# A change to a kernel

A Trainium2 kernel in Tile. Each change is traced through the code before it is run; then its result is given, and at the end why.

## The inputs

The reference program's inputs, by name, type and shape:

~~~text
x: float32 [8, 56, 56, 192]
L0_conv_p_w: float32 [576, 192]
L0_conv_p_b: float32 [576]
L0_conv_q_w: float32 [576, 192]
L0_conv_q_b: float32 [576]
L0_conv_v_w: float32 [576, 192]
L0_conv_v_b: float32 [576]
L0_conv_o_w: float32 [192, 576]
L0_conv_o_b: float32 [192]
L0_conv_slope: float32 [1, 576]
L0_conv_t1_w0: float32 [32, 1]
L0_conv_t1_b0: float32 [32]
L0_conv_t1_ws: float32 [3, 32, 32]
L0_conv_t1_bs: float32 [3, 32]
L0_conv_t1_wo: float32 [576, 32]
L0_conv_t1_bo: float32 [576]
L0_conv_t2_w0: float32 [32, 1]
L0_conv_t2_b0: float32 [32]
L0_conv_t2_ws: float32 [3, 32, 32]
L0_conv_t2_bs: float32 [3, 32]
L0_conv_t2_wo: float32 [576, 32]
L0_conv_t2_bo: float32 [576]
L1_conv_p_w: float32 [576, 192]
L1_conv_p_b: float32 [576]
L1_conv_q_w: float32 [576, 192]
L1_conv_q_b: float32 [576]
L1_conv_v_w: float32 [576, 192]
L1_conv_v_b: float32 [576]
L1_conv_o_w: float32 [192, 576]
L1_conv_o_b: float32 [192]
L1_conv_slope: float32 [1, 576]
L1_conv_t1_w0: float32 [32, 1]
L1_conv_t1_b0: float32 [32]
L1_conv_t1_ws: float32 [3, 32, 32]
L1_conv_t1_bs: float32 [3, 32]
L1_conv_t1_wo: float32 [576, 32]
L1_conv_t1_bo: float32 [576]
L1_conv_t2_w0: float32 [32, 1]
L1_conv_t2_b0: float32 [32]
L1_conv_t2_ws: float32 [3, 32, 32]
L1_conv_t2_bs: float32 [3, 32]
L1_conv_t2_wo: float32 [576, 32]
L1_conv_t2_bo: float32 [576]
L2_conv_dw_kernel: float32 [7, 7, 1, 192]
L2_conv_dw_bias: float32 [192]
L2_conv_ln_gamma: float32 [192]
L2_conv_ln_beta: float32 [192]
L2_conv_w0: float32 [192, 768]
L2_conv_b0: float32 [768]
L2_conv_w1: float32 [768, 192]
L2_conv_b1: float32 [192]
L2_conv_gamma: float32 [192]
L3_conv_Wq: float32 [192, 192]
L3_conv_Wk: float32 [192, 192]
L3_conv_Wv: float32 [192, 192]
L3_conv_Wfc: float32 [192, 192]
L3_conv_bfc: float32 [192]
L3_conv_pos_embedding: float32 [13, 13]
~~~

## The kernel

This version passes the check below. Parts that the changes do not touch are left out, as marked.

~~~python
import math
from contextlib import ExitStack
import numpy as np
import concourse.bacc as bacc
import concourse.bass as bass
import concourse.tile as tile
from concourse import mybir
from concourse.bass_utils import run_bass_kernel_spmd
from concourse.masks import make_identity
F32 = mybir.dt.float32
AF = mybir.ActivationFunctionType
ALU = mybir.AluOpType
AX = mybir.AxisListType
PSUM = bass.MemoryType.PSUM
DRAM = bass.MemoryType.DRAM
B, H, W, C = 8, 56, 56, 192
T = H * W
HALF = [slice(0, 64), slice(64, 128)]
CH = 96
TT = 448
NT = T // TT
D1 = 576
DC = 64
GN_EPS = 1e-5
def view(ap, offset, dims):
    return bass.AP(ap.tensor, ap.offset + offset, [ap.ap[0], *dims])
def chunked(ap):
    return ap.rearrange("(k p) t -> p k t", p=CH)
class Net:
    def __init__(self, ctx, tc, dram, inputs):
        self.tc, self.nc, self.dram, self.inp = tc, tc.nc, dram, inputs
        nc = self.nc
        self.const = ctx.enter_context(tc.tile_pool(name="const", bufs=1))
        self.ident = self.const.tile([128, 128], F32, name="ident")
        make_identity(nc, self.ident)
        self.pmat = self.const.tile([128, 6, 128], F32, name="pmat")
        nc.sync.dma_start(self.pmat, inputs["pmat"])
        self.gneps = self.const.tile([128, 1], F32, name="gneps")
        nc.gpsimd.memset(self.gneps, GN_EPS)
    def gn_apply(self, out, x, gn, b, k):
        self.nc.vector.tensor_scalar(
            out, x, gn[:, k, b, 0:1], gn[:, k, b, 1:2], ALU.mult, ALU.add
        )
    def pair_gn_tile(self, name):
        return self.const.tile([128, B // 2, 3, 2], F32, name=name)
    def pair_gn_finish(self, pool, st, gn, j):
        nc = self.nc
        mv = pool.tile([128, 3, 2], F32, name="gn_mv", bufs=2)
# ... lines 49 to 63 left out
        mean = pool.tile([128, 3], F32, name="gn_mean", bufs=2)
        nc.vector.tensor_copy(mean, grouped(mv[:, :, 0]))
        dev = pool.tile([128, 3], F32, name="gn_dev", bufs=2)
# ... lines 67 to 69 left out
        std = pool.tile([128, 3], F32, name="gn_std", bufs=2)
        nc.scalar.activation(std, grouped(dev), AF.Sqrt, bias=self.gneps)
        nc.vector.reciprocal(gn[:, j, :, 0], std)
        nc.vector.scalar_tensor_tensor(
            gn[:, j, :, 1], mean, -1.0, gn[:, j, :, 0], ALU.mult, ALU.mult
        )
    def load_pair(self, to, xs, j, tok):
        self.nc.sync.dma_start(to, xs[j, :, :, tok].rearrange("k p t -> p k t"))
    def store_pair(self, xs, j, tok, of):
        self.nc.gpsimd.dma_start(xs[j, :, :, tok].rearrange("k p t -> p k t"), of)
    def store_samples(self, xs, j, tok, of):
        for s in range(2):
            self.nc.gpsimd.dma_start(xs[j + 4 * s, 0:128, tok], of[:, s, :])
            self.nc.gpsimd.dma_start(xs[j + 4 * s, 128:C, tok], of[HALF[s], 2, :])
    def decay_tables(self, L, p, tables):
        nc, inp = self.nc, self.inp
        tv = p.tile([32, 111], F32, name="tv", bufs=1)
        nc.sync.dma_start(tv, inp["tvec"])
        pows = []
        for c in range(5):
            m = min(128, D1 - 128 * c)
            sl = p.tile([128, 1], F32, name="sl")
            nc.sync.dma_start(sl[:m], inp[f"{L}_slope"][128 * c : 128 * c + m, :])
            nc.vector.tensor_scalar(sl[:m], sl[:m], 0.0, 1.0, ALU.max, ALU.min)
            nc.vector.tensor_scalar(sl[:m], sl[:m], 1.0 - 0.95, 0.95, ALU.mult, ALU.add)
            pw = p.tile([128, 64], F32, name="pw", bufs=5)
            nc.gpsimd.memset(pw[:m, 0:1], 1.0)
            n = 1
            while n < 64:
# ... lines 99 to 102 left out
                if n < 64:
                    sq = p.tile([128, 1], F32, name="sl")
                    nc.vector.tensor_mul(sq[:m], sl[:m], sl[:m])
                    sl = sq
            pows.append(pw)
        for d in range(2):
            t = f"{L}_t{d + 1}"
            w0 = p.tile([32, 2], F32, name="w0")
            nc.sync.dma_start(w0[:, 0:1], inp[f"{t}_w0"])
            nc.sync.dma_start(w0[:, 1:2], inp[f"{t}_b0"])
            ws = p.tile([32, 3, 32], F32, name="ws")
            nc.sync.dma_start(ws, inp[f"{t}_ws"])
            bs = p.tile([32, 3], F32, name="bs")
            nc.sync.dma_start(bs, inp[f"{t}_bs"])
            wo = p.tile([32, D1], F32, name="wo")
            nc.sync.dma_start(wo, inp[f"{t}_wo"])
            bo = p.tile([128, 5], F32, name="bo")
            nc.sync.dma_start(bo, inp[f"{t}_bo"])
            h = p.tile([32, 111], F32, name="h")
            nc.vector.tensor_scalar(h, tv, w0[:, 0:1], w0[:, 1:2], ALU.mult, ALU.add)
            nc.vector.tensor_scalar(h, h, 0.0, None, ALU.max)
            for i in range(3):
                hp = self.bank2()[:32, 0, :111]
                nc.tensor.matmul(hp, ws[:, i, :], h, start=True, stop=True)
                h = p.tile([32, 111], F32, name="h")
                nc.vector.tensor_scalar(h, hp, bs[:, i : i + 1], 0.0, ALU.add, ALU.max)
            for c in range(5):
                m = min(128, D1 - 128 * c)
                ap = self.bank2()[:, 0, :111]
                nc.tensor.matmul(
                    ap[:m], wo[:, 128 * c : 128 * c + m], h, start=True, stop=True
                )
                a = p.tile([128, 112], F32, name="a")
                nc.gpsimd.memset(a[:m, 111:112], 0.0)
                back = view(pows[c][:m], 55, [[-1, 55]])
                for lo, hi, dec in ((0, 55, back), (55, 111, pows[c][:m, 0:56])):
                    nc.vector.scalar_tensor_tensor(
                        view(a[:m], 110 - lo, [[-1, hi - lo]]),
                        ap[:m, lo:hi],
                        bo[:m, c : c + 1],
                        dec,
                        ALU.add,
                        ALU.mult,
                    )
                nc.sync.dma_start(tables[d][128 * c : 128 * c + m, :], a[:m])
    def input_stats(self, xs, gn, j0, p):
        nc = self.nc
        for j in (j0, j0 + 1):
            st = self.tp.tile([128, 3, 14, 6], F32, name="st", bufs=2)
            for t in range(NT):
                x = p.tile([128, 3, TT], F32, name="x", bufs=7)
                self.load_pair(x, xs, j, slice(t * TT, (t + 1) * TT))
                for k in range(3):
                    nc.vector.bn_stats(st[:, k, t, :], x[:, k, :])
            self.pair_gn_finish(self.tp, st[:, :, :NT], gn, j)
    def tno_qv(self, L, j0, xs, gn, qv):
        nc, p, inp = self.nc, self.tp, self.inp
        GT = 256
        wb = p.tile([128, 3, 2 * D1], F32, name="wq", bufs=1)
# ... lines 162 to 164 left out
        def load(g):
            t0, n = g * GT, min(GT, T - g * GT)
            x = p.tile([128, 2, 3, GT], F32, name="t6")
            of = xs[j0 : j0 + 2, :, :, t0 : t0 + n].rearrange("j k p t -> p (j k) t")
            nc.sync.dma_start(x[:, :, :, :n].rearrange("p j k t -> p (j k) t"), of)
            return x, t0, n
        def normalize(x, t0, n):
            for j in range(2):
                for k in range(3):
                    nc.scalar.activation(
                        x[:, j, k, :n],
                        x[:, j, k, :n],
                        AF.Identity,
                        bias=gn[:, j0 + j, k, 1:2],
                        scale=gn[:, j0 + j, k, 0:1],
                    )
        def unit(x, s, m, c0, n, z):
            pps = [(c, min(256, n - c), self.bank2()) for c in range(0, n, 256)]
            for part in range(2):
                for c, k, pp in pps:
                    for j in range(2):
                        for b in range(2):
                            rows = HALF[b] if part else slice(0, 128)
                            nc.tensor.matmul(
                                pp[:m, b, 256 * j : 256 * j + k],
                                x[rows, j, 2 if part else b, s : s + m],
                                w[rows, part, c0 + c : c0 + c + k],
                                start=part == 0 and j == 0,
                                stop=part == 1 and j == 1,
                            )
            for c, k, pp in pps:
                nc.vector.tensor_add(
                    z[:m, c : c + k, :],
                    view(pp[:m], 0, [[1, k], [256, 4]]),
                    view(bias[:m], c0 + c, [[1, k], [0, 4]]),
                )
        def multiply(m, n, z, at, c0):
            k = n // 128
            prod = p.tile([128, 4, DC * 4], F32, name="t4", bufs=2)
            half = z[:m, :n, :].rearrange("p (n h c) b -> p n h (c b)", h=2, c=DC)
            nc.vector.tensor_mul(prod[:m, :k], half[:, :, 0], half[:, :, 1])
            n0 = c0 // 128
            nc.sync.dma_start(
                qv[2 * n0 : 2 * n0 + 2 * k, at : at + m, :].rearrange("n t e -> t n e"),
                prod[:m, :k].rearrange("p n (h e) -> p (n h) e", h=2),
            )
        groups = -(-T // GT)
        loaded = [load(0), load(1)]
        normalize(*loaded[0])
        late = None
        for g in range(groups):
            x, t0, n = loaded.pop(0)
            for s in range(0, n, 128):
                m = min(128, n - s)
                for c0 in range(0, 2 * D1, 512):
                    k = min(512, 2 * D1 - c0)
                    z = p.tile([128, 512, 4], F32, name="t8")
                    unit(x, s, m, c0, k, z)
                    nc.scalar.activation(z[:m, :k, :], z[:m, :k, :], AF.Silu)
                    if late is not None:
                        multiply(*late)
                    late = (m, k, z, t0 + s, c0)
                    if c0 == 0 and s == 0 and g + 2 < groups:
                        loaded.append(load(g + 2))
                    if c0 == 512 and s + 128 >= n and g + 1 < groups:
                        normalize(*loaded[0])
                    yield 5.3 * k / 512
        multiply(*late)
    def tno_toeplitz(self, j0, tables, qv, o):
        nc, p = self.nc, self.tz
        PR = H // 2
        NW = 16 * H
        def load(n):
            blk, d = divmod(n, 2)
            q = p.tile([128, PR, 4 * DC], F32, name="q", bufs=2)
            if d == 0:
                for half in range(2):
                    by = qv[2 * blk + half, :T].rearrange("(i r w) e -> r w i e", r=2, w=W)
                    for r in range(2):
                        to = q[64 * r : 64 * r + 56, :].rearrange("p i e -> p (i e)")
                        to = view(to, half * 128, [[256, PR], [1, 128]])
                        nc.sync.dma_start(to, by[r])
            else:
                of = qv[2 * blk : 2 * blk + 2].rearrange("n (h w) e -> (n h) (w e)", w=W)
                nc.sync.dma_start(q.rearrange("p i e -> p (i e)"), of)
            return q
        def matrices(k):
            if k >= NT3:
                return
            blk, a = divmod(k, 3)
            tm, tab = self.tms[k % 3], tables[a // 2]
            for s in range(2):
                n, lo, c = (16, s * NW, 32 * s + 16 * a) if a < 2 else (32, 0, 32 * s)
                src = bass.AP(
                    tab.tensor, tab.offset + (blk * DC + c) * 112, [[1, H], [112, n], [1, H]]
                )
                rows = slice(0, H) if a < 2 else slice(64 * s, 64 * s + H)
                to = tm[rows, lo : lo + n * H].rearrange("p (c w) -> p c w", w=H)
                nc.sync.dma_start(to, src)
            if a < 2:
                nc.gpsimd.tensor_copy(tm[64 : 64 + H, : 2 * NW], tm[0:H, : 2 * NW])
        def along(d, q, ot, g):
            pt = self.bank2()
            for j in range(4):
                c = 4 * g + j
                for s in range(2):
                    for r in range(2):
                        rows = slice(64 * r, 64 * r + 56)
                        if d == 0:
                            tm, at = self.tms[c // 16], s * NW + c % 16 * H
                            x = q[rows, :, (32 * s + c) * 4 : (32 * s + c + 1) * 4]
                        else:
                            tm, at = self.tms[2], c * H
                            x = view(q[rows], (s * PR * 32 + c) * 4, [[128, PR], [1, 4]])
                        nc.tensor.matmul(
                            pt[64 * s : 64 * s + 64, r, j * 112 : (j + 1) * 112],
                            tm[rows, at : at + 64],
                            x,
                            start=True,
                            stop=True,
                        )
            nc.scalar.copy(
                view(ot, 4 * g, [[112 * 32, 2], [32, 112], [1, 4]]),
                view(pt, 0, [[512, 2], [1, 112], [112, 4]]),
            )
        def turned(d, ot, s, r, i0, n):
            pz = self.bank2().rearrange("p k (i q) -> p (k i) q", q=128)
            for i in range(n):
                at = (r * PR + i0 + i) * 128
                nc.tensor.transpose(pz[:, i, :120], ot[:120, at : at + 128], self.ident[:120, :120])
            if d == 0:
                to = view(s, (r + 2 * i0) * W + 55, [[2 * W, n], [T, 2], [-1, W]])
                nc.vector.tensor_copy(to, view(pz, 0, [[128, n], [64, 2], [1, 56]]))
            else:
                to = view(s, r * T + 55 * W + i0, [[-W, H], [PR, 2], [1, n]])
                nc.vector.tensor_add(to, to, view(pz, 0, [[1, 56], [64, 2], [128, n]]))
        NS, NT3 = 2 * (D1 // DC), 3 * (D1 // DC)
        loaded = [load(0), load(1)]
        for k in range(3):
            matrices(k)
        for n in range(NS):
            blk, d = divmod(n, 2)
            q = loaded.pop(0)
            ot = p.tile([128, 2 * PR * 128], F32, name="ot", bufs=1)
            if d == 0:
                s = p.tile([128, 2, T], F32, name="s", bufs=1)
            for g in range(8):
                along(d, q, ot, g)
                if g % 4 == 3:
                    if d == 0:
                        matrices(3 * blk + 3 + g // 4)
                    elif g == 7:
                        matrices(3 * blk + 5)
                    if g == 7 and n + 2 < NS:
                        loaded.append(load(n + 2))
                    yield 3.2
            for u in range(8):
                turned(d, ot, s, u // 4, u % 4 * 7, 7)
                if u == 7 and d == 1:
                    for half in range(2):
                        for b in range(4):
                            part, row = divmod(blk * DC + 32 * half, 128)
                            if part < 4:
                                part += b // 2 * 4
                            else:
                                part, row = 8, row + b // 2 * 64
                            nc.gpsimd.dma_start(
                                o[j0 + b % 2, part, row : row + 32, :],
                                s[32 * b : 32 * b + 32, half, :],
                            )
                if u % 4 == 3:
                    yield 3.2
    def tno_out(self, L, j0, xs, gn, o, ys, gn_next):
        nc, p, inp = self.nc, self.tp, self.inp
        N = 224
        wo = p.tile([128, 2 * D1 + 5 * C + 7], F32, name="wo", bufs=1)
        pw = wo[:, : 2 * D1].rearrange("p (k c) -> p k c", k=2)
        ow = wo[:, 2 * D1 : 2 * D1 + 5 * C].rearrange("p (k c) -> p k c", k=5)
        pb, ob = wo[:, 2 * D1 + 5 * C : -2], wo[:, -2:]
        for to, name in ((pw, "pw"), (ow, "ow"), (pb, "pb"), (ob, "ob")):
            nc.sync.dma_start(to, inp[f"{L}_{name}"])
        def load(j, t):
            tok = slice(t * N, (t + 1) * N)
            x6 = p.tile([128, 2, 3, N], F32, name="t6")
            self.load_pair(x6[:, 0], xs, j, tok)
            s = p.tile([128, 9, N], F32, name="t8")
            nc.sync.dma_start(s, o[j, :, :, tok].rearrange("k p t -> p k t"))
            return x6, s
        def normalize(j, x6):
            for k in range(3):
                nc.vector.tensor_scalar(
                    x6[:, 1, k, :],
                    x6[:, 0, k, :],
                    gn[:, j, k, 0:1],
                    gn[:, j, k, 1:2],
                    ALU.mult,
                    ALU.add,
                )
        def step(now, before, after):
# ... lines 364 to 368 left out
            P = self.bank2()
            po2, rem = P[:, 0, 256 : 256 + N], P[:, 1, 256 : 256 + N]
            mm = nc.tensor.matmul
            if now:
                for c in range(4):
# ... lines 374 to 395 left out
            if before:
                for b in range(2):
                    mm(P[:, b, :N], ow[HALF[b], 4, 0:128], g[HALF[b], 8], start=False, stop=b == 1 and not now)
            if now:
                for b in range(2):
                    mm(rem[HALF[b]], pw[:, 0, 512:D1], xn[:, b], start=not before, stop=False)
            if before:
                for c in range(4):
                    for b in range(2):
                        mm(po2[HALF[b]], ow[:, c, 128:C], g[:, 4 * b + c], start=False, stop=False)
            for b in range(2):
                if now:
                    mm(rem[HALF[b]], pw[HALF[b], 1, 512:D1], xn[HALF[b], 2], start=False, stop=True)
                if before:
                    e = 1 - b
                    mm(po2[HALF[e]], ow[HALF[e], 4, 128:C], g[HALF[e], 8], start=False, stop=True)
            if now:
                for i in range(2):
                    pg = p.tile([128, 2, 2, N], F32, name="t4", bufs=2)
                    for c in range(2):
                        nc.scalar.activation(
                            pg[:, c],
                            view(gs[i], c * 256, [[512, 2], [1, N]]),
                            AF.Silu,
                            bias=pb[:, 2 * i + c : 2 * i + c + 1],
                        )
                    to = view(s, 2 * i * N, [[N, 2], [4 * N, 2], [1, N]])
                    nc.vector.tensor_mul(to, to, pg)
            if after:
                normalize(*after)
            if before:
                j, t, x6, g, st = before
                y = x6[:, 0]
                nc.vector.scalar_tensor_tensor(
                    y[:, 0:2], P[:, :, :N], ob[:, 0:1], y[:, 0:2], ALU.add, ALU.add
                )
                nc.vector.scalar_tensor_tensor(y[:, 2], po2, ob[:, 1:2], y[:, 2], ALU.add, ALU.add)
            if now:
                pg = p.tile([128, N], F32, name="t4", bufs=2)
                nc.scalar.activation(pg, rem, AF.Silu, bias=pb[:, 4:5])
                nc.vector.tensor_mul(s[:, 8], s[:, 8], pg)
            if before:
                for k in range(3):
                    nc.vector.bn_stats(st[:, k, t, :], y[:, k, :])
                self.store_pair(ys, j, slice(t * N, (t + 1) * N), y)
                if t == T // N - 1:
                    self.pair_gn_finish(p, st, gn_next, j)
        tiles = [(j, t) for j in (j0, j0 + 1) for t in range(T // N)]
        before = None
        ahead = load(*tiles[0])
        normalize(j0, ahead[0])
        for n, (j, t) in enumerate(tiles):
            if t == 0:
                st = p.tile([128, 3, T // N, 6], F32, name="st", bufs=2)
            now = (j, t, *ahead, st)
            after = None
            if n + 1 < len(tiles):
                ahead = load(*tiles[n + 1])
                after = tiles[n + 1][0], ahead[0]
            step(now, before, after)
# ... lines 456 to 458 left out
    def tno_layers(self, x0, x1, x2, gn):
        tc, nc = self.tc, self.nc
        LS = ("L0", "L1")
        tables = [
            [self.dram.tile([D1, 112], F32, name=f"{L}_tab{d}") for d in range(2)] for L in LS
        ]
        qvs = {
            (i, j0): self.dram.tile([D1 // 32, 64 * W, 128], F32, name=f"qv{i}{j0}")
            for i in range(2)
            for j0 in (0, 2)
        }
        o = [self.dram.tile([B // 2, 9, 128, T], F32, name=f"{L}_sum") for L in LS]
        x = (x0, x1, x2)
        with ExitStack() as ctx:
            self.tp = ctx.enter_context(tc.tile_pool(name="tp", bufs=3))
            ps = ctx.enter_context(tc.tile_pool(name="tn_ps", bufs=4, space=PSUM))
            self.bank2 = lambda: ps.tile([128, 2, 512], F32, name="bank2")
            Q = lambda i, j0: self.tno_qv(LS[i], j0, x[i], gn[i], qvs[i, j0])
            O = lambda i, j0: self.tno_out(LS[i], j0, x[i], gn[i], o[i], x[i + 1], gn[i + 1])
            TZ = lambda i, j0: self.tno_toeplitz(j0, tables[i], qvs[i, j0], o[i])
            QT, OT, TT_ = 25 * 2.25 * 5.3, 28 * 10.7, 72 * 3.2
            def weave(lane, steps=None, lo=0.04, hi=0.92):
                total, done, given = sum(t for _, t in lane), 0.0, 0.0
                for gen, _ in lane:
                    for dt in gen:
                        done += dt
                        want = (done / total - lo) / (hi - lo) * TT_
                        while steps is not None and given < want:
                            more = next(steps, None)
                            if more is None:
                                break
                            given += more
                for more in steps or ():
                    pass
            none = self.tp.tile([112, 512], F32, name="t4", bufs=2)
            nc.gpsimd.memset(none, 0.0)
            for qv in qvs.values():
                for n in range(D1 // 32):
                    to = qv[n, T:].rearrange("(p k) e -> p (k e)", p=112)
                    nc.gpsimd.dma_start(to, none)
            with tc.tile_pool(name="tab", bufs=2) as tab:
                self.input_stats(x0, gn[0], 0, tab)
                self.decay_tables("L0", tab, tables[0])
                first = Q(0, 0)
                for n in range(20):
                    next(first)
                self.input_stats(x0, gn[0], 2, tab)
                self.decay_tables("L1", tab, tables[1])
                weave([(first, QT)])
            self.tz = ctx.enter_context(tc.tile_pool(name="tz", bufs=1))
            self.tms = []
            for i in range(3):
                tm = self.tz.tile([120, 32 * H + 8], F32, name=f"tm{i}")
                nc.gpsimd.memset(tm, 0.0)
                self.tms.append(tm)
            weave([(Q(0, 2), QT)], TZ(0, 0))
            weave([(O(0, 0), OT), (Q(1, 0), QT)], TZ(0, 2))
            weave([(O(0, 2), OT), (Q(1, 2), QT)], TZ(1, 0))
            weave([(O(1, 0), OT)], TZ(1, 2))
            weave([(O(1, 2), OT)])
    def convnext(self, L, xs, gn, ys, gn_next, gnd):
        nc, tc, inp = self.nc, self.tc, self.inp
        PR = H // 2
        PO = PR + 1
        with ExitStack() as outer:
            p0 = outer.enter_context(tc.tile_pool(name="cn", bufs=1))
            one = lambda name, shape: p0.tile(shape, F32, name=name)
# ... lines 526 to 536 left out
            eps = one("eps", [128, 1])
            nc.gpsimd.memset(eps, 1e-6)
            y = one("y", [112, PO, 2, 2 * C])
            def conv(j0):
                with tc.tile_pool(name="cv", bufs=2) as p, tc.tile_pool(
                    name="cv_ps", bufs=2, space=PSUM
                ) as ps:
                    def tokens(part):
                        n = 1 if part else 2
                        xts = [p.tile([112, PO, DC, 4], F32, name="xt") for i in range(n)]
                        for xt in xts:
                            nc.gpsimd.memset(xt[:, 0], 0.0)
                        for t in range(NT):
                            tok = slice(t * TT, (t + 1) * TT)
                            x = p.tile([128, 4, TT], F32, name="x")
                            for j in range(2):
                                for s in range(2):
                                    if part and s == 0:
                                        nc.sync.dma_start(x[:, j, :], xs[j0 + j, 2, :, tok])
                                    elif not part:
                                        nc.sync.dma_start(x[:, 2 * j + s, :], xs[j0 + j, s, :, tok])
                            for i in range(2 * n):
                                j, k = (i, 2) if part else (i // 2, i % 2)
                                nc.scalar.activation(
                                    x[:, i, :],
                                    x[:, i, :],
                                    AF.Identity,
                                    bias=gn[:, j0 + j, k, 1:2],
                                    scale=gn[:, j0 + j, k, 0:1],
                                )
                            for i in range(0, 4, 2):
                                pt = ps.tile([112, 2, 512], F32, name="pt")
                                for r in range(2):
                                    for k in range(2 * n):
                                        nc.tensor.transpose(
                                            pt[:, r, k * 128 : (k + 1) * 128],
                                            x[:, k, (i + r) * 112 : (i + r + 1) * 112],
                                            self.ident,
                                        )
                                for k, xt in enumerate(xts):
                                    to = xt[:, 4 * t + i + 1 : 4 * t + i + 3]
                                    of = view(pt, 64 * k, [[512, 2], [1, DC], [64 * n, 4]])
                                    if k:
                                        nc.scalar.copy(to, of)
                                    else:
                                        nc.vector.tensor_copy(to, of)
                        return xts
                    def block(c0, xt):
                        for g in range(0, DC, 8):
                            pc = ps.tile([112, 8, 128], F32, name="pc")
                            for i in range(8):
                                c = c0 + g + i
                                if i % 4 == 0:
                                    cm = p.tile([128, 4, 4, 112], F32, name="cm", bufs=4)
# ... lines 591 to 593 left out
                                for n, k in enumerate((1, 2, 0, 3)):
                                    m0, m1 = 2 if k == 0 else 0, min(PO, PR + 2 - k)
                                    nc.tensor.matmul(
                                        pc[:, i, 4 * m0 : 4 * m1],
                                        cm[:112, i % 4, k, :],
                                        xt[:, m0 - 1 + k : m1 - 1 + k, g + i, :],
                                        start=n == 0 and i % 4 == 0,
                                        stop=n == 3 and i % 4 == 3,
                                    )
                            c = c0 + g
                            gap, at = (64, c) if c >= 128 else (256, c)
                            nc.vector.tensor_add(
                                view(y, at, [[2 * C, 2 * PO], [gap, 2], [1, 8]]),
                                view(pc, 0, [[2, 2 * PO], [1, 2], [128, 8]]),
                                view(dwb, c, [[0, 2 * PO], [0, 2], [1, 8]]),
                            )
                    xa = tokens(0)
# ... lines 611 to 614 left out
            def mlp(j0):
                with tc.tile_pool(name="ml", bufs=2) as p, tc.tile_pool(
                    name="ml_ps", bufs=1, space=PSUM
                ) as ps:
                    self.bank2 = lambda: ps.tile([128, TT], F32, name="pp", bufs=4)[:, None, :]
                    mv = p.tile([112, PO, 4, 2], F32, name="mv", bufs=1)
                    rstd = p.tile([112, PO, 4], F32, name="rstd", bufs=1)
                    ych = y.rearrange("p m j c -> p m (j c)")
                    def stats(m0, m1):
                        for m in range(m0, m1):
                            for b in range(4):
                                st = p.tile([112, 6], F32, name="ln_st", bufs=4)
                                nc.vector.bn_stats(st, ych[:, m, b * C : (b + 1) * C])
                                nc.vector.bn_aggr(mv[:, m, b, :], st)
                        nc.scalar.activation(
                            rstd[:, m0:m1, :], mv[:, m0:m1, :, 1], AF.Sqrt, bias=eps[:112]
                        )
                        nc.vector.reciprocal(rstd[:, m0:m1, :], rstd[:, m0:m1, :])
                    def normalize(m):
                        for b in range(4):
                            v = ych[:, m, b * C : (b + 1) * C]
                            nc.vector.tensor_scalar(
                                v, v, mv[:, m, b, 0:1], rstd[:, m, b : b + 1], ALU.subtract, ALU.mult
                            )
                    def channels(t, j):
                        z = p.tile([128, 3, TT], F32, name="z")
                        for k in range(3):
                            pz = ps.tile([128, 512], F32, name="pz")
                            at = slice(128 * k, 128 * k + 128)
                            for i in range(4):
                                nc.tensor.transpose(
# ... lines 646 to 650 left out
                            if t == 0:
                                pz = ps.tile([128, 512], F32, name="pz")
# ... lines 653 to 655 left out
                    Z = (0, 2, 1)
                    def expand(t, j, z):
                        h = p.tile([128, 2, 6, TT], F32, name="h")
                        for n in range(3):
                            flip = n % 2
                            cs = (2 * n, 2 * n + 1)
                            phs = {(c, s): ps.tile([128, TT], F32, name="pp", bufs=4) for c in cs for s in range(2)}
# ... lines 663 to 677 left out
                    def pieces(t):
                        return [(0, (8 * t - 1) * W, TT)] if t else [(0, 55 * W, W), (W, 0, TT - W)]
                    def contract(t, j, h, st):
                        x = p.tile([128, 3, TT], F32, name="x")
                        for to, at, n in pieces(t):
                            self.load_pair(x[:, :, to : to + n], xs, j, slice(at, at + n))
                        po = [ps.tile([128, TT], F32, name=f"po{k}") for k in range(3)]
# ... lines 685 to 694 left out
                        o = p.tile([128, 3, TT], F32, name="o")
# ... lines 696 to 713 left out
                    sts = [p.tile([128, 3, NT, 6], F32, name=f"st{j}", bufs=1) for j in range(2)]
# ... lines 715 to 730 left out
    def attention(self, L, xs, gnd, ys, vd):
        nc, tc, inp = self.nc, self.tc, self.inp
        HT = T // 8
        ST = HT // 4
        HR = HT * 6
        WR = 49
        NG = 3
        with tc.tile_pool(name="at", bufs=2) as p, tc.tile_pool(
            name="at_ps", bufs=4, space=PSUM
        ) as ps:
            one = lambda name, shape: p.tile(shape, F32, name=name, bufs=1)
            bank2 = lambda: ps.tile([128, 2, 512], F32, name="bank2")
# ... lines 743 to 763 left out
            NE = 5
# ... lines 765 to 770 left out
            def project(b, hh):
                raw = p.tile([CH, 2, 4, 7, W], F32, name="raw", bufs=3)
# ... lines 773 to 780 left out
                xr = p.tile([CH, 2, 4 * 7, W], F32, name="xr", bufs=1)
# ... lines 782 to 793 left out
                v = p.tile([128, 4, 24, 32], F32, name="v", bufs=2)
                for i in range(4):
# ... lines 796 to 805 left out
                    vs = p.tile([ST, 2, 2 * C], F32, name="vs", bufs=3)
# ... lines 807 to 821 left out
                for m in range(2):
                    yield
                    f = p.tile([128, HR + 16], F32, name=f"f{m}", bufs=2)
# ... lines 825 to 848 left out
            def scores(hh, g, i, qf, kf):
# ... lines 850 to 875 left out
                mx = p.tile([128, 16], F32, name="mx", bufs=6)
# ... lines 877 to 879 left out
                sm = p.tile([128, 16], F32, name="sm", bufs=6)
# ... lines 881 to 884 left out
            def weighted(g, es, v, ot):
                po = bank2()
                for i in range(2):
# ... lines 888 to 895 left out
                    et = p.tile([113, 8, 113], F32, name="et", bufs=3)
# ... lines 897 to 918 left out
                )
            def out(b, hh, raw, ot):
                oj = ot.rearrange("p (t j) -> p t j", j=6)
                for k in range(2):
# ... lines 923 to 948 left out
            def step(gen):
                try:
                    next(gen)
                except StopIteration as end:
                    return end.value
                return None
# ... lines 955 to 960 left out
            for n, (b, hh) in enumerate(units):
# ... lines 962 to 964 left out
                ot = p.tile([128, HR], F32, name="ot")
# ... lines 966 to 981 left out
def acts(dram, name, shape=(C, T)):
    return [dram.tile(list(shape), F32, name=f"{name}_{b}") for b in range(B)]
def _col5(v):
    return np.concatenate([v, np.zeros(64, v.dtype)]).reshape(5, 128).T
def pairs(x):
    a, b = x[: B // 2], x[B // 2 :]
    return np.stack([a[:, :128], b[:, :128], np.concatenate([a[:, 128:], b[:, 128:]], 1)], 1)
# ... lines 989 to 1014 left out
    at = np.arange(W)
# ... lines 1016 to 1032 left out
def attention_arrays(L, g):
    a = {f"{L}_{n}": g(n) for n in ("Wq", "Wk", "Wv", "Wfc")}
    a[f"{L}_bfc"] = g("bfc").reshape(2, CH).T
    at = np.arange(49)
    by = at[None] // 7 - at[:, None] // 7 + 6, at[None] % 7 - at[:, None] % 7 + 6
    pos = np.zeros((128, 49), np.float32)
    pos[0:49] = pos[64:113] = g("pos_embedding")[by]
    a[f"{L}_pos"] = pos
    return a
def masks():
    off = np.float32(-1e30)
    at = np.arange(49)
    parted = lambda late: np.where(late[:, None] == late[None], np.float32(0.0), off)
    lower, right = parted(at // 7 >= 4), parted(at % 7 >= 4)
    m = np.zeros((128, 3, 8, 49), np.float32)
    m[0:49, 1, 7] = right
    m[64:113, 2] = lower[:, None]
    return m
# ... lines 1051 to 1053 left out
    at = np.arange(128)
# ... lines 1055 to 1065 left out
def kernel(**inputs):
# ... lines 1067 to 1078 left out
    inp = {
        n[3:]: nc.dram_tensor(n, a.shape, F32, kind="ExternalInput").ap() for n, a in arrays.items()
    }
    out = nc.dram_tensor("out", (B, C, T), F32, kind="ExternalOutput").ap()
    with tile.TileContext(nc) as tc, ExitStack() as ctx:
        dram = ctx.enter_context(tc.tile_pool(name="dram", bufs=1, space=DRAM))
        net = Net(ctx, tc, dram, inp)
        gn = [net.pair_gn_tile(f"gn{i}") for i in range(4)]
        gnd = dram.tile([B * C, 2], F32, name="gnd")
        x0 = inp["x"]
        x1, x2 = (dram.tile([B // 2, 3, 128, T], F32, name=f"x{i}") for i in (1, 2))
        x3 = dram.tile([B, C, T], F32, name="x3")
# ... lines 1091 to 1098 left out
~~~

## The check

Each version is built for the chip and then run in the instruction-level simulator with its race detector on. The run must end, and the outputs must be finite and agree with the reference within bounds. A version can fail by a data race, a semaphore race, a deadlock, NaN or inf, wrong values, a read of memory that it has not written, or a refusal by the build. The simulator fills memory that was never written with NaN and refuses most reads of bytes that still belong to an earlier tile. Tile gives a tile its slot at its first write; tiles of one tag take their slots in the order in which the code first writes them, while other ready work may be reordered; a deadlock over slots is found when the kernel is built. The race detector takes semaphore waits and drains, with what follows from them, as order. Queue order serves between TensorE's matmuls and transposes, except in the row-tile case below; on another engine it does not order a compute instruction's write after an earlier compute instruction's read, whatever the distance. It also counts as data races, when nothing orders them, two engines on one PSUM bank and 32-partition quadrant, reads included; two matmuls from different row tiles of one tiling mode into one bank and quadrant; and two Pool instructions in which different Q7 cores both read or both write the same 16 partitions, the cores being counted from each operand's start partition. A wait on an engine's compute instruction covers its earlier compute instructions. Most reads of SBUF or PSUM bytes last written under another tensor's name are refused, padding included.

## Change 1, to the kernel above

~~~diff
--- before.py
+++ after.py
@@ -200,14 +200,19 @@
                 )
         def multiply(m, n, z, at, c0):
             k = n // 128
-            prod = p.tile([128, 4, DC * 4], F32, name="t4", bufs=2)
+            for f in stores:
+                f()
+            prod = p.tile([128, 4, DC * 4], F32, name="t4")
             half = z[:m, :n, :].rearrange("p (n h c) b -> p n h (c b)", h=2, c=DC)
             nc.vector.tensor_mul(prod[:m, :k], half[:, :, 0], half[:, :, 1])
             n0 = c0 // 128
-            nc.sync.dma_start(
-                qv[2 * n0 : 2 * n0 + 2 * k, at : at + m, :].rearrange("n t e -> t n e"),
-                prod[:m, :k].rearrange("p n (h e) -> p (n h) e", h=2),
-            )
+            stores[:] = [
+                lambda: nc.sync.dma_start(
+                    qv[2 * n0 : 2 * n0 + 2 * k, at : at + m, :].rearrange("n t e -> t n e"),
+                    prod[:m, :k].rearrange("p n (h e) -> p (n h) e", h=2),
+                )
+            ]
+        stores = []
         groups = -(-T // GT)
         loaded = [load(0), load(1)]
         normalize(*loaded[0])
@@ -230,56 +235,41 @@
                         normalize(*loaded[0])
                     yield 5.3 * k / 512
         multiply(*late)
+        stores[0]()
     def tno_toeplitz(self, j0, tables, qv, o):
         nc, p = self.nc, self.tz
         PR = H // 2
-        NW = 16 * H
         def load(n):
             blk, d = divmod(n, 2)
-            q = p.tile([128, PR, 4 * DC], F32, name="q", bufs=2)
+            q = p.tile([128, H, 128], F32, name="q", bufs=2)
             if d == 0:
-                for half in range(2):
-                    by = qv[2 * blk + half, :T].rearrange("(i r w) e -> r w i e", r=2, w=W)
-                    for r in range(2):
-                        to = q[64 * r : 64 * r + 56, :].rearrange("p i e -> p (i e)")
-                        to = view(to, half * 128, [[256, PR], [1, 128]])
-                        nc.sync.dma_start(to, by[r])
+                for half, eng in ((0, nc.sync), (1, nc.scalar)):
+                    of = qv[2 * blk + half, :T].rearrange("(h w) e -> w h e", w=W)
+                    eng.dma_start(q[64 * half : 64 * half + W], of)
             else:
                 of = qv[2 * blk : 2 * blk + 2].rearrange("n (h w) e -> (n h) (w e)", w=W)
-                nc.sync.dma_start(q.rearrange("p i e -> p (i e)"), of)
+                nc.scalar.dma_start(q.rearrange("p i e -> p (i e)"), of)
             return q
-        def matrices(k):
-            if k >= NT3:
-                return
-            blk, a = divmod(k, 3)
-            tm, tab = self.tms[k % 3], tables[a // 2]
-            for s in range(2):
-                n, lo, c = (16, s * NW, 32 * s + 16 * a) if a < 2 else (32, 0, 32 * s)
-                src = bass.AP(
-                    tab.tensor, tab.offset + (blk * DC + c) * 112, [[1, H], [112, n], [1, H]]
-                )
-                rows = slice(0, H) if a < 2 else slice(64 * s, 64 * s + H)
-                to = tm[rows, lo : lo + n * H].rearrange("p (c w) -> p c w", w=H)
-                nc.sync.dma_start(to, src)
-            if a < 2:
-                nc.gpsimd.tensor_copy(tm[64 : 64 + H, : 2 * NW], tm[0:H, : 2 * NW])
-        def along(d, q, ot, g):
+        def matrices(n):
+            blk, d = divmod(n, 2)
+            tab = tables[d]
+            for half in range(2):
+                at = tab.offset + (blk * DC + 32 * half) * 112
+                src = bass.AP(tab.tensor, at, [[1, H], [112, 32], [1, H]])
+                to = self.tms[n % 2][64 * half : 64 * half + H, : 32 * H]
+                nc.scalar.dma_start(to.rearrange("p (c w) -> p c w", w=H), src)
+        def along(n, q, ot, g):
+            tm = self.tms[n % 2]
             pt = self.bank2()
             for j in range(4):
                 c = 4 * g + j
                 for s in range(2):
                     for r in range(2):
                         rows = slice(64 * r, 64 * r + 56)
-                        if d == 0:
-                            tm, at = self.tms[c // 16], s * NW + c % 16 * H
-                            x = q[rows, :, (32 * s + c) * 4 : (32 * s + c + 1) * 4]
-                        else:
-                            tm, at = self.tms[2], c * H
-                            x = view(q[rows], (s * PR * 32 + c) * 4, [[128, PR], [1, 4]])
                         nc.tensor.matmul(
                             pt[64 * s : 64 * s + 64, r, j * 112 : (j + 1) * 112],
-                            tm[rows, at : at + 64],
-                            x,
+                            tm[rows, c * H : c * H + 64],
+                            q[rows, PR * s : PR * s + PR, 4 * c : 4 * c + 4],
                             start=True,
                             stop=True,
                         )
@@ -293,15 +283,26 @@
                 at = (r * PR + i0 + i) * 128
                 nc.tensor.transpose(pz[:, i, :120], ot[:120, at : at + 128], self.ident[:120, :120])
             if d == 0:
-                to = view(s, (r + 2 * i0) * W + 55, [[2 * W, n], [T, 2], [-1, W]])
+                to = view(s, r * T + i0 * W + 55, [[W, n], [PR * W, 2], [-1, W]])
                 nc.vector.tensor_copy(to, view(pz, 0, [[128, n], [64, 2], [1, 56]]))
             else:
                 to = view(s, r * T + 55 * W + i0, [[-W, H], [PR, 2], [1, n]])
                 nc.vector.tensor_add(to, to, view(pz, 0, [[1, 56], [64, 2], [128, n]]))
-        NS, NT3 = 2 * (D1 // DC), 3 * (D1 // DC)
-        loaded = [load(0), load(1)]
-        for k in range(3):
-            matrices(k)
+        def store(blk, s, half):
+            for b in range(4):
+                part, row = divmod(blk * DC + 32 * half, 128)
+                if part < 4:
+                    part += b // 2 * 4
+                else:
+                    part, row = 8, row + b // 2 * 64
+                to = o[j0 + b % 2, part, row : row + 32, :]
+                nc.gpsimd.dma_start(to, s[32 * b : 32 * b + 32, half, :])
+        NS = 2 * (D1 // DC)
+        loaded = []
+        for n in range(2):
+            loaded.append(load(n))
+            matrices(n)
+        late = []
         for n in range(NS):
             blk, d = divmod(n, 2)
             q = loaded.pop(0)
@@ -309,31 +310,24 @@
             if d == 0:
                 s = p.tile([128, 2, T], F32, name="s", bufs=1)
             for g in range(8):
-                along(d, q, ot, g)
+                along(n, q, ot, g)
                 if g % 4 == 3:
-                    if d == 0:
-                        matrices(3 * blk + 3 + g // 4)
-                    elif g == 7:
-                        matrices(3 * blk + 5)
                     if g == 7 and n + 2 < NS:
                         loaded.append(load(n + 2))
+                        matrices(n + 2)
                     yield 3.2
+                    for f in late:
+                        store(*f)
+                    late = []
             for u in range(8):
                 turned(d, ot, s, u // 4, u % 4 * 7, 7)
-                if u == 7 and d == 1:
-                    for half in range(2):
-                        for b in range(4):
-                            part, row = divmod(blk * DC + 32 * half, 128)
-                            if part < 4:
-                                part += b // 2 * 4
-                            else:
-                                part, row = 8, row + b // 2 * 64
-                            nc.gpsimd.dma_start(
-                                o[j0 + b % 2, part, row : row + 32, :],
-                                s[32 * b : 32 * b + 32, half, :],
-                            )
                 if u % 4 == 3:
                     yield 3.2
+                    for f in late:
+                        store(*f)
+                    late = [(blk, s, u // 4)] if d == 1 else []
+        for f in late:
+            store(*f)
     def tno_out(self, L, j0, xs, gn, o, ys, gn_next):
         nc, p, inp = self.nc, self.tp, self.inp
         N = 224
@@ -411,7 +405,7 @@
                     mm(po2[HALF[e]], ow[HALF[e], 4, 128:C], g[HALF[e], 8], start=False, stop=True)
             if now:
                 for i in range(2):
-                    pg = p.tile([128, 2, 2, N], F32, name="t4", bufs=2)
+                    pg = p.tile([128, 2, 2, N], F32, name="t4")
                     for c in range(2):
                         nc.scalar.activation(
                             pg[:, c],
@@ -425,13 +419,13 @@
                 normalize(*after)
             if before:
                 j, t, x6, g, st = before
-                y = x6[:, 0]
+                x, y = x6[:, 0], g[:, 0:3]
                 nc.vector.scalar_tensor_tensor(
-                    y[:, 0:2], P[:, :, :N], ob[:, 0:1], y[:, 0:2], ALU.add, ALU.add
+                    y[:, 0:2], P[:, :, :N], ob[:, 0:1], x[:, 0:2], ALU.add, ALU.add
                 )
-                nc.vector.scalar_tensor_tensor(y[:, 2], po2, ob[:, 1:2], y[:, 2], ALU.add, ALU.add)
+                nc.vector.scalar_tensor_tensor(y[:, 2], po2, ob[:, 1:2], x[:, 2], ALU.add, ALU.add)
             if now:
-                pg = p.tile([128, N], F32, name="t4", bufs=2)
+                pg = p.tile([128, N], F32, name="t4")
                 nc.scalar.activation(pg, rem, AF.Silu, bias=pb[:, 4:5])
                 nc.vector.tensor_mul(s[:, 8], s[:, 8], pg)
             if before:
@@ -463,9 +457,7 @@
             [self.dram.tile([D1, 112], F32, name=f"{L}_tab{d}") for d in range(2)] for L in LS
         ]
         qvs = {
-            (i, j0): self.dram.tile([D1 // 32, 64 * W, 128], F32, name=f"qv{i}{j0}")
-            for i in range(2)
-            for j0 in (0, 2)
+            j0: self.dram.tile([D1 // 32, 64 * W, 128], F32, name=f"qv{j0}") for j0 in (0, 2)
         }
         o = [self.dram.tile([B // 2, 9, 128, T], F32, name=f"{L}_sum") for L in LS]
         x = (x0, x1, x2)
@@ -473,9 +465,9 @@
             self.tp = ctx.enter_context(tc.tile_pool(name="tp", bufs=3))
             ps = ctx.enter_context(tc.tile_pool(name="tn_ps", bufs=4, space=PSUM))
             self.bank2 = lambda: ps.tile([128, 2, 512], F32, name="bank2")
-            Q = lambda i, j0: self.tno_qv(LS[i], j0, x[i], gn[i], qvs[i, j0])
+            Q = lambda i, j0: self.tno_qv(LS[i], j0, x[i], gn[i], qvs[j0])
             O = lambda i, j0: self.tno_out(LS[i], j0, x[i], gn[i], o[i], x[i + 1], gn[i + 1])
-            TZ = lambda i, j0: self.tno_toeplitz(j0, tables[i], qvs[i, j0], o[i])
+            TZ = lambda i, j0: self.tno_toeplitz(j0, tables[i], qvs[j0], o[i])
             QT, OT, TT_ = 25 * 2.25 * 5.3, 28 * 10.7, 72 * 3.2
             def weave(lane, steps=None, lo=0.04, hi=0.92):
                 total, done, given = sum(t for _, t in lane), 0.0, 0.0
@@ -490,12 +482,6 @@
                             given += more
                 for more in steps or ():
                     pass
-            none = self.tp.tile([112, 512], F32, name="t4", bufs=2)
-            nc.gpsimd.memset(none, 0.0)
-            for qv in qvs.values():
-                for n in range(D1 // 32):
-                    to = qv[n, T:].rearrange("(p k) e -> p (k e)", p=112)
-                    nc.gpsimd.dma_start(to, none)
             with tc.tile_pool(name="tab", bufs=2) as tab:
                 self.input_stats(x0, gn[0], 0, tab)
                 self.decay_tables("L0", tab, tables[0])
@@ -503,11 +489,16 @@
                 for n in range(20):
                     next(first)
                 self.input_stats(x0, gn[0], 2, tab)
+                none = tab.tile([112, 512], F32, name="none", bufs=1)
+                nc.gpsimd.memset(none, 0.0)
+                for qv in qvs.values():
+                    to = qv[:, T:].rearrange("n (p k) e -> p n (k e)", p=112)
+                    nc.gpsimd.dma_start(to, view(none, 0, [[0, D1 // 32], [1, 512]]))
                 self.decay_tables("L1", tab, tables[1])
                 weave([(first, QT)])
             self.tz = ctx.enter_context(tc.tile_pool(name="tz", bufs=1))
             self.tms = []
-            for i in range(3):
+            for i in range(2):
                 tm = self.tz.tile([120, 32 * H + 8], F32, name=f"tm{i}")
                 nc.gpsimd.memset(tm, 0.0)
                 self.tms.append(tm)
~~~

### Trace

**Step 1. Hunks in order.**
- H1 `multiply`: the store of `prod` is deferred in the list `stores`; tag `t4` goes from `bufs=2` to the pool's 3.
- H2: a final `stores[0]()`. `load` in `tno_toeplitz` gives `q` the shape [128, 56, 128], with loads on `nc.sync` and `nc.scalar`. `matrices(n)` fills `self.tms[n % 2]` on `nc.scalar`. `along` has one operand form for both directions.
- H3 `turned`, d == 0: new destination view. `store(blk, s, half)` is split out, with a new prologue.
- H4 main loop: `matrices(n + 2)` after `g == 7`; stores of `s` go through `late`.
- H5, H6 `tno_out`: `t4` at 3 buffers; `y` becomes `g[:, 0:3]`.
- H7 to H10: `qvs` keyed by `j0` only; padding written by one DMA per `qv` from `none`, now in pool `tab`; two `tms`.

**Step 2. Does the deferred lambda see the wrong variables?** `n0`, `k`, `at`, `m`, `prod` are locals of one `multiply` call, so each lambda keeps its own. Call 1: `stores` is empty, prod1 is computed, lambda1 is kept. Call 2: lambda1 runs, then prod2 gets its tile. Last call: the previous lambda runs, then `stores[0]()` issues the last one. `stores = []` executes before any `multiply`. No prod is lost or sent twice, and each store is traced before the next `t4` tile is made, so three slots cannot block. While `first` is paused after 20 trips, the printed work in between takes no `t4` tile.

**Step 3. Layout of q, d == 0.** `qv[2 * blk + half, :T]` as "w h e" goes to `q[64 * half : 64 * half + W]`: partition 64·half + w, then row h, then e = 4c + b. Both sides are 56 × 56 × 128. Row block r therefore holds channel half r. For d == 1, "(n h) (w e)" puts channel half n on partitions 64n + h, each with w and then e: 56·128 = 7168 elements, the whole row of `q`. The old d == 1 view started at (s·28·32 + c)·4 = 3584s + 4c with step 128, which is `q[rows, 28s + i, 4c:4c+4]`. The new form is identical there.

Partitions 56–63 and 120–127 are not loaded for d == 0. Every matmul reads `slice(64 * r, 64 * r + 56)`, so they stay unread.

**Step 4. Weights.** `matrices` writes rows 64·half to 64·half + 55 from channel blk·64 + 32·half + c, columns 56c onward. `along` reads `tm[rows, c * H : c * H + 64]` on row block r, so channel 32r + c meets channel half r of `q`. The last c = 31 reads 1736 to 1799 of 1800; the 8 tail columns are from the `memset`. The table offset reaches 55 + 55 = 110 in a row of 112. Output rows 56–63 are junk but written and finite, and the views of `pz` in `turned` do not take them.

**Step 5. Output order.** Does anything still expect s to be the channel half for d == 0? `pt[64s + w', r, ...]` now means spatial half s and channel half r. The unchanged copy puts it at ot[64s + w', (28r + i)·128 + 32b + c]. `turned` transposes to pz[(b, c), i, 64s + w']. The new view writes r·T + (i0 + i)·W + s·28·W + 55 − w'. For r = 1, i0 = 21, i = 6, s = 1, w' = 0: 3136 + 27·56 + 1568 + 55 = 6271, the last element of 6272. The halves of image rows land in order. For d == 1 the view has r·T and PR for s, already this meaning. The values agree.

**Step 6. PSUM.** Row tile r still writes bank r of `pt`, and s selects partitions 0–63 or 64–127. Two row tiles therefore never share a bank. Each matmul has `start=True, stop=True` on its own columns, so clearing written-bits in the bank harms no partial sum; the Trainium skill says the bits are cleared, not the data.

**Step 7. Reuse of tms and q.** n = 0 and 1 are filled in the prologue. After along(0, ..., 7), `load(2)` takes the slot of q0 and `matrices(2)` rewrites tms[0]; all readers of both precede it in the code. n = 1 uses tms[1], untouched. At n = 15 index 17 is fetched; n = 16 fetches nothing, as 18 < 18 is false. Could the DMA on the ACT queue wait for matmuls that need a later ACT copy? The last matmuls of `along` need banks freed by earlier readers of `bank2` tiles, and those readers precede the DMA in the code. No cycle follows. Two queues fill q for d == 0, on disjoint partitions; Tile makes the matmuls wait for their writers.

**Step 8. Late stores of s, one buffer.** For n = 1: after u = 3 `late` is (0, s, 0); that half, `s[:, 0]`, is complete, as r = u // 4 was 0 for all its adds. After u = 7 half 0 is stored and half 1 is pending. n = 2 calls `p.tile` for the new `s`, but its first write is in `turned`. The pending store is traced after `g == 3`, earlier than that write. The tuple holds the old tile, so rebinding `s` does no harm. At n = 17 the closing loop stores half 1, and `weave` drains the generator before `O` reads `o`. The single slot is freed in time.

**Step 9. y in g.** Who still reads `g[:, 0:3]`? The printed matmuls with `g[:, 4 * b + c]` precede the vector write in the code, and the write itself needs `P` and `po2`. Part of the matmuls is left out (lines 374 to 395), ahead of the printed ones and thus also earlier. Shape [128, 3, 224] fits `store_pair`. Residual `x` is `x6[:, 0]`, unnormalized, since `normalize` writes `x6[:, 1]`. The operands are one PSUM input, one SBUF input and a scalar, all starting at partition 0.

t8 slots: ahead, now and before make three. Loading tile n + 1 needs the slot of n − 2, whose store was traced in step n − 1. That does not deadlock.

**Step 10. Shared qv.** Q(1, 0) writes `qv0` beside TZ(0, 2), which reads `qv2`; TZ(0, 0) was drained before. Q(1, 2) writes `qv2` beside TZ(1, 0), after TZ(0, 2). These are write-after-read pairs on one DRAM tile, and Tile tracks them. The skill's warning that a queue does not order DMAs is met by Tile's semaphores. Token rows stop at T, so the padding stays zero for layer 1.

**Step 11. Padding DMA.** Destination [112, 18, 512], with 448 rows = 112·4. Source `view(none, 0, [[0, 18], [1, 512]])` has the same shape; the Trainium skill's DMA page allows a source to repeat. It makes 2016 runs of 2 KiB, 126 per engine over 16. `none` is memset first, and the DMA is traced before TZ(0, 0).

**Step 12. Space.** `t4` adds 4096 bytes and the third `tm` removes 7200; `q` keeps 28672. In the `tab` phase `none` adds 2048 bytes, where the `tz` tiles (over 120000 bytes) are absent. Removed names `NW` and `NT3` have no remaining use in the printed lines.

**Step 13. Weighing.** No fault was found. The riskiest accesses are the deferred read of the single `s` buffer, closed by the `late` loop after `g == 3`, ahead of the next `turned`; and the write of `y` over `g`, closed by its place after every matmul on `g`. The remaining doubt lies in left-out lines and in the builder's treatment of the broadcast DMA. The forecast is that the version passes.

Verdict before the run: it passes the check (chance of passing: 88 in 100).

### Result

The version passed the check. It also gave the right result on a Trainium2 chip.

## Why change 1 passed

A near version produced NaN or inf:

~~~text
NonfiniteError: qv00_89 has 114688 nan elements, 12.5%
~~~

From that version to this one (the hunks that bear on the fault; 7 others are left out):

~~~diff
--- before.py
+++ after.py
@@ -231,38 +236,29 @@
                     yield 5.3 * k / 512
         multiply(*late)
+        stores[0]()
     def tno_toeplitz(self, j0, tables, qv, o):
         nc, p = self.nc, self.tz
         PR = H // 2
-        NW = 16 * H
         def load(n):
             blk, d = divmod(n, 2)
-            q = p.tile([128, PR, 4 * DC], F32, name="q", bufs=2)
+            q = p.tile([128, H, 128], F32, name="q", bufs=2)
             if d == 0:
-                for half in range(2):
-                    by = qv[2 * blk + half, :T].rearrange("(i r w) e -> r w i e", r=2, w=W)
-                    for r in range(2):
-                        to = q[64 * r : 64 * r + 56, :].rearrange("p i e -> p (i e)")
-                        to = view(to, half * 128, [[256, PR], [1, 128]])
-                        nc.sync.dma_start(to, by[r])
+                for half, eng in ((0, nc.sync), (1, nc.scalar)):
+                    of = qv[2 * blk + half, :T].rearrange("(h w) e -> w h e", w=W)
+                    eng.dma_start(q[64 * half : 64 * half + W], of)
             else:
                 of = qv[2 * blk : 2 * blk + 2].rearrange("n (h w) e -> (n h) (w e)", w=W)
-                nc.sync.dma_start(q.rearrange("p i e -> p (i e)"), of)
+                nc.scalar.dma_start(q.rearrange("p i e -> p (i e)"), of)
             return q
-        def matrices(k):
-            if k >= NT3:
-                return
-            blk, a = divmod(k, 3)
-            tm, tab = self.tms[k % 3], tables[a // 2]
-            for s in range(2):
-                n, lo, c = (16, s * NW, 32 * s + 16 * a) if a < 2 else (32, 0, 32 * s)
-                src = bass.AP(
-                    tab.tensor, tab.offset + (blk * DC + c) * 112, [[1, H], [112, n], [1, H]]
-                )
-                rows = slice(0, H) if a < 2 else slice(64 * s, 64 * s + H)
-                to = tm[rows, lo : lo + n * H].rearrange("p (c w) -> p c w", w=H)
-                nc.sync.dma_start(to, src)
-            if a < 2:
-                nc.gpsimd.tensor_copy(tm[64 : 64 + H, : 2 * NW], tm[0:H, : 2 * NW])
-        def along(d, q, ot, g):
+        def matrices(n):
+            blk, d = divmod(n, 2)
+            tab = tables[d]
+            for half in range(2):
+                at = tab.offset + (blk * DC + 32 * half) * 112
+                src = bass.AP(tab.tensor, at, [[1, H], [112, 32], [1, H]])
+                to = self.tms[n % 2][64 * half : 64 * half + H, : 32 * H]
+                nc.scalar.dma_start(to.rearrange("p (c w) -> p c w", w=H), src)
+        def along(n, q, ot, g):
+            tm = self.tms[n % 2]
             pt = self.bank2()
             for j in range(4):
@@ -464,7 +458,5 @@
         ]
         qvs = {
-            (i, j0): self.dram.tile([D1 // 32, 64 * W, 128], F32, name=f"qv{i}{j0}")
-            for i in range(2)
-            for j0 in (0, 2)
+            j0: self.dram.tile([D1 // 32, 64 * W, 128], F32, name=f"qv{j0}") for j0 in (0, 2)
         }
         o = [self.dram.tile([B // 2, 9, 128, T], F32, name=f"{L}_sum") for L in LS]
@@ -498,9 +490,14 @@
                     next(first)
                 self.input_stats(x0, gn[0], 2, tab)
+                none = tab.tile([112, 512], F32, name="none", bufs=1)
+                nc.gpsimd.memset(none, 0.0)
+                for qv in qvs.values():
+                    to = qv[:, T:].rearrange("n (p k) e -> p n (k e)", p=112)
+                    nc.gpsimd.dma_start(to, view(none, 0, [[0, D1 // 32], [1, 512]]))
                 self.decay_tables("L1", tab, tables[1])
                 weave([(first, QT)])
             self.tz = ctx.enter_context(tc.tile_pool(name="tz", bufs=1))
             self.tms = []
-            for i in range(3):
+            for i in range(2):
                 tm = self.tz.tile([120, 32 * H + 8], F32, name=f"tm{i}")
                 nc.gpsimd.memset(tm, 0.0)
~~~

The code decides this. `load(n)` for d == 1 reads `qv[2 * blk : 2 * blk + 2]` whole: 2 × 3584 tokens × 128 = 917504 elements. `multiply` writes only tokens below T = 3136, so 448 tokens per slice need another writer.

The near version has the old loads and keys but no padding write at all. Its message, 114688 nan elements in `qv00_89`, equals 2 × 448 × 128, and 448/3584 is the stated 12.5%. The failing read is likely the first d == 1 load of TZ(0, 0). The check's rule that unwritten memory is NaN does the rest.

Here `to = qv[:, T:].rearrange("n (p k) e -> p n (k e)", p=112)` and the DMA from the zeroed `none` cover 18 slices × 448 tokens for both `qvs`. They are traced before TZ(0, 0), on rows that Q never touches. They also hold for layer 1, because both layers share the tile. The kernel before the change had the same protection, from a `none` under tag `t4` and one DMA per slice.

The padding lands in partitions 56–63 and 120–127 of `q`, which `rows` of `along` skips, so by the code it would not enter a matmul. The near version's behaviour on a chip was not run.

The trace in hindsight. Step 11 decided it: destination [112, 18, 512], `none` set first, the DMA ahead of TZ(0, 0). Step 10 adds that token rows stop at T, so the zeros last into layer 1. Step 3 has the d == 1 layout with partition 64n + h, but the trace never says outright that h = 56 to 63 reads the padding, and step 13 ranks other accesses above it. Step 9 rested partly on left-out lines 374 to 395. The pass settles, for the build and the check, the broadcast source, the late stores of `s` and `y` over `g`; the stated chip run gave the right result as well.

To carry over. When a change moves or removes the code that fills padding of a DRAM tile, find each load that reads the whole tile and check that the fill covers every padded row before the first such load, even if no matmul uses those rows.
